# A change to a kernel

A Trainium2 kernel in raw Bass. Each change is traced through the code before it is run; then its result is given, and at the end why.

## The inputs

From the reference program:

~~~python
kernel_name = 'mk_sandwich_d1_jaxref_r4_d12b7d'
~~~

The reference program's inputs, by name, type and shape:

~~~text
L0_attn_query: float32 [8, 1024, 256]
L0_attn_mask: int32 [2, 512]
L0_attn_q_w: float32 [256, 256]
L0_attn_q_b: float32 [256]
L0_attn_k_w: float32 [256, 256]
L0_attn_k_b: float32 [256]
L0_attn_v_w: float32 [256, 256]
L0_attn_v_b: float32 [256]
L0_attn_out_w: float32 [256, 256]
L0_attn_out_b: float32 [256]
L0_ffn_gate_w: float32 [16, 256]
L0_ffn_w_gate: float32 [16, 256, 128]
L0_ffn_w_up: float32 [16, 256, 128]
L0_ffn_w_down: float32 [16, 128, 256]
L0_ffn_sw_gate: float32 [256, 128]
L0_ffn_sw_up: float32 [256, 128]
L0_ffn_sw_down: float32 [128, 256]
~~~

## The kernel

This version passes the check below. Parts that the changes do not touch are left out, as marked.

~~~python
import concourse.bass as bass
from concourse import mybir
from contextlib import ExitStack
BATCHES, SEQ, D = 8, 1024, 256
HEADS = 16
DH = D // HEADS
CH = 128
CHUNKS = SEQ // CH
HALF = SEQ // 2
HC = HALF // CH
KD = D // 128
QUADS = HEADS // 4
STEPS = 2 * QUADS
UNITS = STEPS * CHUNKS
RING = 3
VW = 2 * DH
EXPERTS, HID, TOPK = 16, 128, 8
ALL_E = EXPERTS + 1
TOKENS = BATCHES * SEQ
GROUP = 512
GROUPS = TOKENS // GROUP
EPS = 1e-5
RSQRT_SEED = 0x5F3759DF
F32 = mybir.dt.float32
F32R = mybir.dt.float32r
I32 = mybir.dt.int32
ALU = mybir.AluOpType
ACT = mybir.ActivationFunctionType
AX_X = mybir.AxisListType.X
PARTS = [(0, 0), (1, 0), (0, 1)]
JOBS = {
    23: ("XT", 1, 0, None), 24: ("XT", 1, 1, None), 27: ("XT", 1, 2, None), 28: ("XT", 1, 3, None),
}
for _s in range(STEPS):
    JOBS[8 * _s + 1] = ("SH", 0, _s + 1, None)
for _kind, _off, _i, _at in (
        ("OP", -1, 0, (5, 6, 7, 8)), ("OP", -1, 2, (15, 16, 20, 21)),
        ("QK", 1, 0, (29, 30, 31, 32, 35, 36, 37, 38)), ("V", 1, 0, (39, 40, 43, 44, 45, 46, 47, 48)),
        ("QK", 1, 4, (51, 52, 53, 54, 55, 56, 59, 60))):
    for _n, _u in enumerate(_at):
        JOBS[_u] = (_kind, _off, _i + _n // 2, _n % 2)
X_STATS = {0: 0, 2: 1, 5: 2, 6: 3, 7: 4, 8: 5, 9: 6, 10: 7}
A_STATS = {14: (0, 0), 15: (0, 1), 17: (0, 2), 20: (0, 3), 30: (1, 0), 32: (1, 1), 36: (1, 2), 38: (1, 3)}
SPLITS = {35: (0, 0, 0), 43: (0, 1, 0), 62: (0, 0, 1), 11: (-1, 1, 1)}
RECIPS = {27: (0, 0, 0), 34: (0, 1, 0), 58: (0, 0, 1), 3: (-1, 1, 1)}
SEEDS = {16: "x", 21: "a0", 40: "a1"}
FIRST_JOBS = [("XT", i) for i in range(4)] + [("QK", i) for i in range(8)]
PER_BATCH = {"XT": 4, "QK": 8, "V": 4, "SH": 8, "OP": 4}
def skipped(job, first, last):
    kind, off, i, part = job
    return off == -1 and first or off == 1 and last or last and kind == "SH" and i == STEPS
def wait_apart(engine, semaphore, value, passed):
    engine.wait_ge(semaphore, value)
    engine.sem_inc(passed, 1)
def attention_stage(nc, x, x1, wq, wk, wv, wo, biases, ob, ident_dram):
    xv = x.rearrange("(n p) d -> p n d", p=CH)
    x1v = x1.rearrange("(n p) d -> p n d", p=CH)
    ctx = ExitStack()
    with ctx:
        def sb(name, shape, dt=F32):
            return ctx.enter_context(nc.sbuf_tensor(name, shape, dt))
        def pb(name, shape):
            return ctx.enter_context(nc.psum_tensor(name, shape, F32))
        def sem(name):
            return ctx.enter_context(nc.semaphore(name))
# ... lines 66 to 72 left out
        qk_parts = sb("qk_parts", [128, 4, SEQ], F32R)
        probs_both = sb("probs", [128, 2, 4, HALF])
        first_parts = probs_both[:, :, :, :].rearrange("p i (a b) h -> p (i a) (b h)", a=2).bitcast(F32R)
        def projected(B, m):
            return first_parts if isinstance(B, int) and B == 0 and m == 1 else qk_parts
        def half_of(B, i, w):
            half, n = i // 2 % 2, i % 2
            return projected(B, i // 4)[:, 2 * n + w, half * HALF:(half + 1) * HALF]
        qk_stack = [sb(f"qk_stack{q}", [128, 2, 2, SEQ], F32R) for q in range(QUADS)]
        q_stack = [[qk_stack[q][:, p, 0, :] for p in range(2)] for q in range(QUADS)]
        k_stack = [[qk_stack[q][:, p, 1, :] for p in range(2)] for q in range(QUADS)]
        v_stage = sb("v_stage", [128, CHUNKS, HEADS, DH])
        v_quad = [sb(f"v_quad{q}", [128, CHUNKS, 4 * VW]) for q in range(QUADS)]
        probs = [probs_both[:, i, :, :] for i in range(2)]
        score_max = [sb(f"score_max{f}", [128, 4 * HC, 2]) for f in range(2)]
        row_max = sb("row_max", [128, 4 * HC])
        shift_row = [sb(f"shift_row{f}", [4 * HC, CH], F32R) for f in range(2)]
        o_sb = sb("o_sb", [128, HALF])
        o_part = [sb(f"o_part{f}", [128, HALF]) for f in range(2)]
        sum_part = [sb(f"sum_part{f}", [128, HALF]) for f in range(2)]
        cT = [[sb(f"cT_hi{f}", [128, KD, HALF], F32R), sb(f"cT_lo{f}", [128, KD, HALF], F32R)] for f in range(2)]
        attn_out = [sb(f"attn_out{f}", [128, HC, D]) for f in range(2)]
        x_res = sb("x_res", [128, HC, D])
        stats = sb("stats", [128, CHUNKS, 6])
        stats_a = [sb(f"stats_a{f}", [128, HC, 6]) for f in range(2)]
        scaled = x_res[:, 0:KD, :]
        mv_x = sb("mv_x", [128, CHUNKS, 2])
        mv_a = [sb(f"mv_a{f}", [128, HC, 2]) for f in range(2)]
        rstd_x = sb("rstd_x", [128, CHUNKS])
        rstd_a = [sb(f"rstd_a{f}", [128, HC]) for f in range(2)]
        newton = sb("newton", [128, CHUNKS])
        newton_a = [sb(f"newton_a{f}", [128, HC]) for f in range(2)]
        var_x = sb("var_x", [128, CHUNKS])
        var_a = [sb(f"var_a{f}", [128, HC]) for f in range(2)]
        w_raw = {n: probs[0][:, i, :].rearrange("p (k d) -> p k d", k=KD) for i, n in enumerate("qkvo")}
        st_bank = [pb(f"st_bank{i}", [128, HALF]) for i in range(RING)]
        sm_bank = [pb(f"sm_bank{i}", [128, HALF]) for i in range(RING)]
        o_bank = pb("o_bank", [128, HALF])
        job_bank = pb("job_bank", [128, 512])
        first_bank = [job_bank, o_bank]
        passed = {e: sem(f"passed_{e}") for e in ("dve", "pool", "sp")}
        const_loaded = sem("const_loaded")
        stacks_set = sem("stacks_set")
# ... lines 116 to 124 left out
        op_biased = sem("op_biased")
        mean_a_ready = sem("mean_a_ready")
        res_loaded = sem("res_loaded")
        x1_ready = sem("x1_ready")
        pool_chain = sem("pool_chain")
        x1_stored = sem("x1_stored")
        stack_loaded = [sem(f"stack_loaded{q}") for q in range(QUADS)]
        v_copied = sem("v_copied")
        st_ready = sem("st_ready")
        exp_done = sem("exp_done")
        pv_done = sem("pv_done")
        smax_ready = sem("smax_ready")
        smax_read = sem("smax_read")
        row_max_ready = sem("row_max_ready")
        gathered = sem("gathered")
        recip_ready = sem("recip_ready")
        divided = sem("divided")
        ctx_hi = sem("ctx_hi")
        ctx_split = sem("ctx_split")
        shift_loaded = sem("shift_loaded")
        o_stored = sem("o_stored")
        job_ready = {k: sem(f"{k}_ready") for k in PER_BATCH}
        job_read = {k: sem(f"{k}_read") for k in PER_BATCH}
        job_hi = {k: sem(f"{k}_hi") for k in ("XT", "QK")}
        seed_order = [("x", 0), ("x", 1)]
        for B in range(BATCHES):
            seed_order += ([("x", B + 2)] if B + 2 < BATCHES else []) + [("a0", B), ("a1", B)]
        def seed_no(chain, B):
            return seed_order.index((chain, B))
        def nth(kind, B, i):
            return B * PER_BATCH[kind] + (i + 1)
        GATHER_INC = 16 * 2 * 4
        def split_no(B, f, k):
            return 4 * B + 2 * k + f
        STACK_INC = 16 * (4 * 3 + 2)
        block = ctx.enter_context(nc.Block())
        @block.sync
        def _(sp):
# ... lines 163 to 169 left out
            def load_x(B):
                wait_apart(sp, job_ready["XT"], nth("XT", B - 1, 3), passed["sp"])
                sp.dma_start(x_in[:, :, :], xv[:, bass.ds(B * CHUNKS, CHUNKS), :]).then_inc(x_loaded, 16)
# ... lines 173 to 186 left out
            def load_shift(B, s):
                q, f = (s // 2) % QUADS, s % 2
                sp.wait_ge(job_read["SH"], nth("SH", B, s))
                for j in range(4):
                    row = 64 * (j % 2) + 32
                    sp.dma_start(q_stack[q][j // 2][row:row + 1, f * HALF:(f + 1) * HALF].bitcast(F32),
                                 shift_row[f][HC * j:HC * (j + 1), :].bitcast(F32)).then_inc(shift_loaded, 16)
            def gather(B, s):
                q, f = s // 2, s % 2
                if q % 2 == 0 and B + q > 0:
                    sp.wait_ge(ctx_split, split_no(B, f, 0) + 1 if q else split_no(B - 1, f, 1) + 1)
                sp.wait_ge(o_stored, STEPS * B + s + 1)
                for j in range(4):
                    to = 64 * (q % 2) + DH * j
                    sp.dma_start(o_part[f][to:to + DH, :], o_sb[32 * j:32 * j + DH, :]).then_inc(gathered, 16)
                    sp.dma_start(sum_part[f][to:to + DH, :], o_sb[32 * j + DH:32 * j + 2 * DH, :]).then_inc(gathered, 16)
            def load_residual(B, f):
                wait_apart(sp, x1_stored, 16 * (2 * B + f + 1), passed["sp"])
                sp.dma_start(x_res[:, :, :], xv[:, bass.ds(B * CHUNKS + f * HC, HC), :]).then_inc(res_loaded, 16)
            def store_x1(B, f):
                wait_apart(sp, x1_ready, 2 * B + f + 2, passed["sp"])
                sp.dma_start(x1v[:, bass.ds(B * CHUNKS + f * HC, HC), :], x_res[:, :, :]).then_inc(x1_stored, 16)
# ... lines 209 to 215 left out
            def batch(b, first, last, next_last):
                if not first:
                    gather(b - 1, 7)
                    load_residual(b - 1, 0)
                load_shift(b, 1)
                if not first:
                    load_stack(b, 2, False)
                    load_stack(b, 3, False)
                for s in range(3):
                    gather(b, s)
                    load_shift(b, s + 2)
                if not first:
                    store_x1(b - 1, 0)
                    load_residual(b - 1, 1)
                if not (last or next_last):
                    load_x(b + 2)
                gather(b, 3)
                load_shift(b, 5)
                if not last:
                    load_stack(b + 1, 0, False)
                gather(b, 4)
                load_shift(b, 6)
                if not first:
                    store_x1(b - 1, 1)
                if not last:
                    load_stack(b + 1, 1, False)
                gather(b, 5)
                load_shift(b, 7)
                gather(b, 6)
                if not last:
                    load_shift(b, 8)
# ... lines 247 to 255 left out
        def _(pe):
            mm = nc.tensor.matmul
            before = []
            def st(U, s, kc, j, new_step):
                q, f, p, e, tile = s // 2, s % 2, j // 2, j % 2, 4 * U + j
                if new_step is not None:
                    pe.wait_ge(shift_loaded, 64 * (new_step + 1))
                if tile >= RING:
                    pe.wait_ge(exp_done, tile - RING + 1)
                rows = slice(64 * e, 64 * e + 64)
                mm(st_bank[tile % RING][:, :], k_stack[q][p][rows, kc * CH:(kc + 1) * CH],
                   q_stack[q][p][rows, f * HALF:(f + 1) * HALF], start=True, stop=True).then_inc(st_ready, 1)
            def smax(S, s, kc, half, e):
                q, f = s // 2, s % 2
                p, c = kc // HC, kc % HC
                tok = f * HALF + c * CH
                n = 32 * S + 4 * kc + 2 * half + e
                if n >= RING:
                    pe.wait_ge(smax_read, n - RING + 1)
                rows = slice(64 * e, 64 * e + 64)
                mm(sm_bank[n % RING][:, :], q_stack[q][p][rows, tok:tok + CH],
                   k_stack[q][p][rows, half * HALF:(half + 1) * HALF], start=True, stop=True).then_inc(smax_ready, 1)
            def pv(U, S, s, kc):
                q = s // 2
                if kc == 0 and not (isinstance(S, int) and S == 0):
                    pe.wait_ge(o_stored, S)
                pe.wait_ge(exp_done, 4 * U + 4)
                for j in range(4):
                    last = mm(o_bank[32 * j:32 * j + 32, :], v_quad[q][:, kc, VW * j:VW * j + 32],
                              probs[0 if kc % 2 == 0 else 1][:, j, :], start=(kc == 0), stop=(kc == CHUNKS - 1))
                last.then_inc(pv_done, 1)
            def job(kind, B, i, part=None, job_bank=job_bank, banks=1):
                if part != 1:
                    if len(before) == banks:
                        k0, B0, i0 = before.pop(0)
                        pe.wait_ge(job_read[k0], nth(k0, B0, i0))
                    before.append((kind, B, i))
                parts = (0, 1) if part is None else (part,)
                if kind == "XT":
                    half, k = i // 2, i % 2
                    pe.wait_ge(x_normed, B * CHUNKS + HC * (half + 1))
                    for c in range(HC):
                        last = nc.tensor.transpose(job_bank[:, c * CH:(c + 1) * CH],
                                                   x_in[:, half * HC + c, k * 128:(k + 1) * 128], ident[:, :])
                elif kind == "QK":
                    m, half, n = i // 4, i // 2 % 2, "qk"[i % 2]
                    if part != 1:
                        pe.wait_ge(job_read["XT"], nth("XT", B, 2 * half + 1))
                    for k in parts:
                        for t, (a, w) in enumerate(PARTS):
                            last = mm(job_bank[:, :], w_parts[n][w][:, k, m * 128:(m + 1) * 128],
                                      xT[a][:, k, half * HALF:(half + 1) * HALF],
                                      start=(k == 0 and t == 0), stop=(k == KD - 1 and t == len(PARTS) - 1))
                elif kind == "V":
                    if part != 1:
                        pe.wait_ge(job_read["XT"], nth("XT", B, 3))
                    steps = [(k, a, w) for k in range(KD) for a, w in PARTS]
                    for c in [2 * i + n for n in parts]:
                        for t, (k, a, w) in enumerate(steps):
                            last = mm(job_bank[:, (c % 2) * D:(c % 2 + 1) * D], xT[a][:, k, c * CH:(c + 1) * CH],
                                      w_parts["v"][w][:, k, :], start=(t == 0), stop=(t == len(steps) - 1))
                elif kind == "SH":
                    pe.wait_ge(row_max_ready, nth("SH", B, i))
                    last = nc.tensor.transpose(job_bank[0:4 * HC, 0:CH], row_max[:, :], ident[:, :])
                else:
                    f, h = i // 2, i % 2
                    if part != 1:
                        pe.wait_ge(ctx_split, split_no(B, f, 1) + 1)
                    steps = [(k, a, w) for k in range(KD) for a, w in PARTS]
                    for c in [2 * h + n for n in parts]:
                        for t, (k, a, w) in enumerate(steps):
                            last = mm(job_bank[:, (c % 2) * D:(c % 2 + 1) * D], cT[f][a][:, k, c * CH:(c + 1) * CH],
                                      w_parts["o"][w][:, k, :], start=(t == 0), stop=(t == len(steps) - 1))
                if part != 0:
                    last.then_inc(job_ready[kind], 1)
# ... lines 331 to 348 left out
            def batch(b, first, last):
                for u in range(UNITS):
                    s, kc = u // CHUNKS, u % CHUNKS
                    U, S = UNITS * b + u, STEPS * b + s
                    maxima = s + 2 < STEPS or not last
                    if kc == 0 and s % 2 == 0:
                        if maxima:
                            B2 = b if s < 6 else b + 1
                            pe.wait_ge(stack_loaded[(s // 2 + 1) % QUADS], STACK_INC * (B2 + 1))
                        pe.wait_ge(v_copied, QUADS * b + s // 2 + 1)
                    def maximum(half, e):
                        if maxima:
                            smax(S + 2, (s + 2) % STEPS, kc, half, e)
                    def scores(j):
                        if u + 1 < UNITS:
                            st(U + 1, (u + 1) // CHUNKS, (u + 1) % CHUNKS, j, S + 1 if kc == CHUNKS - 1 else None)
                        elif not last:
                            st(U + 1, 0, 0, j, S + 1)
                    if u == 0 and first:
                        st(U, s, kc, 3, None)
                    scores(0)
                    scores(1)
                    maximum(0, 0)
                    pv(U, S, s, kc)
                    maximum(0, 1)
                    scores(2)
                    maximum(1, 0)
                    scores(3)
                    if u in JOBS and not skipped(JOBS[u], first, last):
                        kind, off, i, part = JOBS[u]
                        job(kind, b + off, i, part)
                    maximum(1, 1)
# ... lines 381 to 385 left out
        def _(act):
            def job(kind, B, i, job_bank=job_bank):
                act.wait_ge(job_ready[kind], nth(kind, B, i))
                if kind == "XT":
                    half, k = i // 2, i % 2
                    if not (isinstance(B, int) and B == 0):
                        act.wait_ge(job_ready["V"], nth("V", B - 1, 3))
                    nc.scalar.activation(xT[0][:, k, half * HALF:(half + 1) * HALF], job_bank[:, :],
                                         ACT.Identity).then_inc(job_hi["XT"], 1)
                elif kind == "QK":
                    m, n = i // 4, i % 2
                    if B > 0 and i % 4 == 0:
                        for q in ((2, 3) if m == 0 else (0, 1)):
                            act.wait_ge(stack_loaded[q], STACK_INC * (B + m))
                    nc.scalar.activation(half_of(B, i, 0), job_bank[:, :],
                                         ACT.Identity, bias=bias[:, n, m:m + 1]).then_inc(job_hi["QK"], 1)
                elif kind == "V":
                    if i == 0 and not (isinstance(B, int) and B == 0):
                        act.wait_ge(v_copied, QUADS * B)
                    nc.scalar.activation(v_stage[:, 2 * i:2 * i + 2, :, :],
                                         job_bank[:, :].rearrange("p (c h d) -> p c h d", c=2, h=HEADS),
                                         ACT.Copy).then_inc(job_read["V"], 1)
                elif kind == "OP":
                    f, h = i // 2, i % 2
                    if h == 0 and B > 0:
                        act.wait_ge(x1_ready, 2 * B + f)
                    nc.scalar.activation(attn_out[f][:, 2 * h:2 * h + 2, :],
                                         job_bank[:, :].rearrange("p (c d) -> p c d", c=2),
                                         ACT.Copy).then_inc(job_read["OP"], 1)
# ... lines 415 to 420 left out
            def store_o(S):
                act.wait_ge(pv_done, CHUNKS * S)
                if S > 1:
                    act.wait_ge(gathered, GATHER_INC * (S - 1))
                nc.scalar.activation(o_sb[:, :], o_bank[:, :], ACT.Copy).then_inc(o_stored, 1)
            def split_hi(B, f, k):
                act.wait_ge(divided, split_no(B, f, k) + 1)
                if B > 0:
                    act.wait_ge(job_ready["OP"], nth("OP", B - 1, 2 * f + 1))
                nc.scalar.activation(cT[f][0][:, k, :], o_part[f][:, :], ACT.Identity,
                                     bias=bias[:, 2, k:k + 1]).then_inc(ctx_hi, 1)
            def batch(b, first, last):
                for u in range(UNITS):
                    s, kc = u // CHUNKS, u % CHUNKS
                    U, S = UNITS * b + u, STEPS * b + s
                    for j in range(4):
                        act.wait_ge(st_ready, 4 * U + j + 1)
                        if j == 0 and U == 0:
                            act.wait_ge(stack_loaded[2], STACK_INC)
                            act.wait_ge(stack_loaded[3], STACK_INC)
                        if j == 0 and U >= 2:
                            act.wait_ge(pv_done, U - 1)
                        nc.scalar.activation(probs[kc % 2][:, j, :], st_bank[(4 * U + j) % RING][:, :],
                                             ACT.Exp).then_inc(exp_done, 1)
                    if kc == 0 and not (first and s == 0):
                        store_o(S)
                    if u - 1 in JOBS and not skipped(JOBS[u - 1], first, last):
                        kind, off, i, part = JOBS[u - 1]
                        if kind in ("XT", "QK", "V", "OP") and part != 0:
                            job(kind, b + off, i)
                    if u in SPLITS and not (first and SPLITS[u][0]):
                        off, f, k = SPLITS[u]
                        split_hi(b + off, f, k)
            for b in range(BATCHES):
                batch(b, b == 0, b == BATCHES - 1)
            store_o(STEPS * BATCHES)
            job("OP", BATCHES - 1, 0)
            job("OP", BATCHES - 1, 1)
            split_hi(BATCHES - 1, 1, 1)
            job("OP", BATCHES - 1, 2)
            job("OP", BATCHES - 1, 3)
        @block.vector
        def _(dve):
            v = nc.vector
            def ln_x_stats(B, c):
                if c == 0:
                    dve.wait_ge(x_loaded, 16 * (B + 1))
                    if B > 0:
                        dve.wait_ge(x_normed, CHUNKS * B)
                v.bn_stats(stats[:, c, :], x_in[:, c, :]).then_inc(stats_x_done, 1)
            def ln_x_aggr(B, c):
                wait_apart(dve, stats_x_done, CHUNKS * B + c + 1, passed["dve"])
                v.bn_aggr(mv_x[:, c, :], stats[:, c, :]).then_inc(mean_x_ready, 1)
            def ln_a_stats(B, f, c):
                wait_apart(dve, op_biased, PER_BATCH["OP"] * B + 2 * f + c // 2 + 1, passed["dve"])
                if B > 0 and c == 0:
                    dve.wait_ge(x1_ready, 2 * B + f)
                v.bn_stats(stats_a[f][:, c, :], attn_out[f][:, c, :]).then_inc(stats_a_done, 1)
            def ln_a_aggr(B, f, c):
                wait_apart(dve, stats_a_done, HC * (2 * B + f) + c + 1, passed["dve"])
                v.bn_aggr(mv_a[f][:, c, :], stats_a[f][:, c, :]).then_inc(mean_a_ready, 1)
            def seed(n, var, mv, dst):
                v.tensor_scalar(var, mv, EPS, None, ALU.add).then_inc(seed_chain, 1)
                dve.wait_ge(seed_chain, 3 * n + 1)
                v.tensor_scalar(dst.bitcast(I32), var.bitcast(I32), 1, None,
                                ALU.logical_shift_right).then_inc(seed_chain, 1)
                dve.wait_ge(seed_chain, 3 * n + 2)
                v.tensor_scalar(dst.bitcast(I32), dst.bitcast(I32), -1, RSQRT_SEED, ALU.mult,
                                ALU.add).then_inc(seed_chain, 1)
            def seed_x(B):
                dve.wait_ge(mean_x_ready, CHUNKS * (B + 1))
                seed(seed_no("x", B), var_x[:, :], mv_x[:, :, 1], rstd_x[:, :])
            def seed_a(B, f):
                dve.wait_ge(mean_a_ready, HC * (2 * B + f + 1))
                seed(seed_no(f"a{f}", B), var_a[f][:, :], mv_a[f][:, :, 1], rstd_a[f][:, :])
            def reduce(S, s, kc, half):
                f = s % 2
                p, c = kc // HC, kc % HC
                for e in range(2):
                    n = 32 * S + 4 * kc + 2 * half + e
                    dve.wait_ge(smax_ready, n + 1)
                    v.reduce_max(score_max[f][:, HC * (2 * p + e) + c, half:half + 1], sm_bank[n % RING][:, :],
                                 AX_X).then_inc(smax_read, 1)
            def combine_maxima(S, f):
                dve.wait_ge(smax_read, 32 * (S + 1))
                if not (isinstance(S, int) and S == 0):
                    dve.wait_ge(job_ready["SH"], S)
                v.tensor_tensor(row_max[:, :], score_max[f][:, :, 0], score_max[f][:, :, 1],
                                ALU.max).then_inc(row_max_ready, 1)
            def job(kind, B, i, job_bank=job_bank):
                if kind in ("XT", "QK"):
                    dve.wait_ge(job_hi[kind], nth(kind, B, i))
                    if kind == "XT":
                        half, k = i // 2, i % 2
                        at = (slice(None), k, slice(half * HALF, (half + 1) * HALF))
                        v.tensor_tensor(xT[1][at], job_bank[:, :], xT[0][at].bitcast(F32),
                                        ALU.subtract).then_inc(job_read[kind], 1)
                    else:
                        m, n = i // 4, i % 2
                        v.scalar_tensor_tensor(half_of(B, i, 1), job_bank[:, :], bias[:, n, m:m + 1],
                                               half_of(B, i, 0).bitcast(F32), ALU.add,
                                               ALU.subtract).then_inc(job_read[kind], 1)
                    return
                if kind in ("V", "OP"):
                    return
                dve.wait_ge(job_ready[kind], nth(kind, B, i))
                if kind == "SH":
                    f = i % 2
                    S = STEPS * B + i
                    if not (isinstance(S, int) and S < 2):
                        dve.wait_ge(shift_loaded, 64 * (S - 1))
                    v.tensor_scalar(shift_row[f][:, :], job_bank[0:4 * HC, 0:CH], -1.0, None,
                                    ALU.mult).then_inc(job_read["SH"], 1)
            def sum_recip(B, f, k):
                dve.wait_ge(gathered, GATHER_INC * (STEPS * B + 4 * k + 2 + f + 1))
                v.reciprocal(sum_part[f][:, :], sum_part[f][:, :]).then_inc(recip_ready, 1)
            def split_lo(B, f, k):
                dve.wait_ge(ctx_hi, split_no(B, f, k) + 1)
                v.scalar_tensor_tensor(cT[f][1][:, k, :], o_part[f][:, :], bias[:, 2, k:k + 1],
                                       cT[f][0][:, k, :].bitcast(F32), ALU.add, ALU.subtract).then_inc(ctx_split, 1)
            for c in range(CHUNKS):
                ln_x_stats(0, c)
            for c in range(CHUNKS):
                ln_x_aggr(0, c)
            seed_x(0)
            dve.wait_ge(const_loaded, 16 * 8)
            v.tensor_scalar(scaled[:, :, :], w_raw["q"], DH ** -0.5, None, ALU.mult).then_inc(weights_split, 1)
            v.tensor_scalar(bias[:, 0, :], bias_raw[:, 0, :], DH ** -0.5, None, ALU.mult).then_inc(bias_set, 1)
            v.tensor_copy(bias[:, 1:3, :], bias_raw[:, 1:3, :]).then_inc(bias_set, 1)
            dve.wait_ge(bias_set, 2)
            dve.wait_ge(weights_split, 1)
# ... lines 552 to 554 left out
            for i, n in enumerate("qkvo"):
                dve.wait_ge(weights_split, 2 + i)
                v.tensor_tensor(w_parts[n][1][:, :, :], raw[n], w_parts[n][0][:, :, :].bitcast(F32),
                                ALU.subtract).then_inc(weights_split, 1)
            for n, (kind, i) in enumerate(FIRST_JOBS):
                job(kind, 0, i, first_bank[n % 2])
# ... lines 561 to 567 left out
            def batch(b, first, last):
                for u in range(UNITS):
                    s, kc = u // CHUNKS, u % CHUNKS
                    S = STEPS * b + s
                    maxima = s + 2 < STEPS or not last
                    if kc == 0 and not (last and s == STEPS - 1):
                        combine_maxima(S + 1, (s + 1) % 2)
                    if u - 1 in JOBS and not skipped(JOBS[u - 1], first, last):
                        kind, off, i, part = JOBS[u - 1]
                        if part != 0:
                            job(kind, b + off, i)
                    if maxima:
                        reduce(S + 2, (s + 2) % STEPS, kc, 0)
                    if u in SPLITS and not (first and SPLITS[u][0]):
                        off, f, k = SPLITS[u]
                        split_lo(b + off, f, k)
                    if u in RECIPS and not (first and RECIPS[u][0]):
                        off, f, k = RECIPS[u]
                        sum_recip(b + off, f, k)
                    if not last and u in X_STATS:
                        ln_x_stats(b + 1, X_STATS[u])
                    if not first and u in A_STATS:
                        ln_a_stats(b - 1, *A_STATS[u])
                    if u in SEEDS:
                        if SEEDS[u] == "x":
                            if not last:
                                seed_x(b + 1)
                        elif not first:
                            seed_a(b - 1, int(SEEDS[u][1]))
                    if maxima:
                        reduce(S + 2, (s + 2) % STEPS, kc, 1)
                    if not last and u in X_STATS:
                        ln_x_aggr(b + 1, X_STATS[u])
                    if not first and u in A_STATS:
                        ln_a_aggr(b - 1, *A_STATS[u])
            for b in range(BATCHES):
                batch(b, b == 0, b == BATCHES - 1)
            sum_recip(BATCHES - 1, 1, 1)
            for f in range(2):
                if f == 1:
                    split_lo(BATCHES - 1, 1, 1)
                for c in range(HC):
                    ln_a_stats(BATCHES - 1, f, c)
                for c in range(HC):
                    ln_a_aggr(BATCHES - 1, f, c)
                seed_a(BATCHES - 1, f)
        @block.gpsimd
        def _(pool):
            g = nc.gpsimd
            def set_stacks(q):
                g.memset(v_quad[q][:, :, :], 1.0).then_inc(stacks_set, 1)
                for p in range(2):
                    g.memset(q_stack[q][p][:, :].bitcast(F32), 0.0).then_inc(stacks_set, 1)
                    g.memset(k_stack[q][p][:, :].bitcast(F32), 1.0).then_inc(stacks_set, 1)
            def rsqrt(n, dst, var, tmp):
                wait_apart(pool, seed_chain, 3 * (n + 1), passed["pool"])
                for i in range(3):
                    if i:
                        pool.wait_ge(rstd_chain, 12 * n + 4 * i)
                    g.tensor_tensor(tmp, dst, dst, ALU.mult).then_inc(rstd_chain, 1)
                    pool.wait_ge(rstd_chain, 12 * n + 4 * i + 1)
                    g.tensor_tensor(tmp, tmp, var, ALU.mult).then_inc(rstd_chain, 1)
                    pool.wait_ge(rstd_chain, 12 * n + 4 * i + 2)
                    g.tensor_scalar(tmp, tmp, -0.5, 1.5, ALU.mult, ALU.add).then_inc(rstd_chain, 1)
                    pool.wait_ge(rstd_chain, 12 * n + 4 * i + 3)
                    g.tensor_tensor(dst, dst, tmp, ALU.mult).then_inc(rstd_chain, 1)
                wait_apart(pool, rstd_chain, 12 * (n + 1), passed["pool"])
            def norm_x(B):
                rsqrt(seed_no("x", B), rstd_x[:, :], var_x[:, :], newton[:, :])
                for c in range(CHUNKS):
                    g.tensor_scalar(x_in[:, c, :], x_in[:, c, :], mv_x[:, c, 0:1], rstd_x[:, c:c + 1],
                                    ALU.subtract, ALU.mult).then_inc(x_normed, 1)
            def add_bias(B, f):
                for h in range(2):
                    wait_apart(pool, job_read["OP"], nth("OP", B, 2 * f + h), passed["pool"])
                    at = attn_out[f][:, 2 * h:2 * h + 2, :]
                    g.tensor_tensor(at, at, out_bias[:, :, :], ALU.add).then_inc(op_biased, 1)
            def divide(B, f, k):
                wait_apart(pool, recip_ready, split_no(B, f, k) + 1, passed["pool"])
                g.tensor_tensor(o_part[f][:, :], o_part[f][:, :], sum_part[f][:, :], ALU.mult).then_inc(divided, 1)
            def copy_v(B, q, first):
                wait_apart(pool, job_read["V"], nth("V", B, 3), passed["pool"])
                if not first:
                    wait_apart(pool, pv_done, UNITS * (B - 1) + 16 * (q + 1), passed["pool"])
                g.tensor_copy(v_quad[q][:, :, :].rearrange("p c (h w) -> p c h w", h=4)[:, :, :, 0:DH],
                              v_stage[:, :, 4 * q:4 * q + 4, :]).then_inc(v_copied, 1)
            def residual(B, f):
                H = 2 * B + f
                rsqrt(seed_no(f"a{f}", B), rstd_a[f][:, :], var_a[f][:, :], newton_a[f][:, :])
                for c in range(HC):
                    g.tensor_scalar(attn_out[f][:, c, :], attn_out[f][:, c, :], mv_a[f][:, c, 0:1], rstd_a[f][:, c:c + 1],
                                    ALU.subtract, ALU.mult).then_inc(pool_chain, 1)
                wait_apart(pool, res_loaded, 16 * (H + 1), passed["pool"])
                wait_apart(pool, pool_chain, HC * (H + 1), passed["pool"])
                g.tensor_tensor(x_res[:, :, :], attn_out[f][:, :, :], x_res[:, :, :], ALU.add).then_inc(x1_ready, 1)
            pool.sem_inc(x1_ready, 1)
            set_stacks(0)
            norm_x(0)
            for q in range(1, QUADS):
                set_stacks(q)
            wait_apart(pool, stacks_set, 5 * QUADS, passed["pool"])
            for q in range(3):
                copy_v(0, q, True)
            def batch(b, first, last):
                copy_v(b, 3, first)
                if not first:
                    divide(b - 1, 1, 1)
                    add_bias(b - 1, 0)
                if not last:
                    norm_x(b + 1)
                if not first:
                    residual(b - 1, 0)
                    add_bias(b - 1, 1)
                divide(b, 0, 0)
                divide(b, 1, 0)
                if not first:
                    residual(b - 1, 1)
                if not last:
                    for q in range(3):
                        copy_v(b + 1, q, False)
                divide(b, 0, 1)
# ... lines 689 to 694 left out
def expert_stage(nc, x1, out, comb_dram, gate_w, w_gate, w_up, w_down, sw_gate, sw_up, sw_down, ident_dram):
    x1v = x1.rearrange("(n p) d -> p n d", p=CH)
    outv = out.rearrange("(n p) d -> p n d", p=CH)
    GC = GROUP // CH
    WC = 3 * D
    ctx = ExitStack()
    with ctx:
        def sb(name, shape, dt=F32):
            return ctx.enter_context(nc.sbuf_tensor(name, shape, dt))
        def pb(name, shape):
            return ctx.enter_context(nc.psum_tensor(name, shape, F32))
        def sem(name):
            return ctx.enter_context(nc.semaphore(name))
# ... lines 708 to 751 left out
        S = {n: sem(n) for n in names}
        w_loaded = [sem(f"w_loaded{i}") for i in range(2)]
        cb_loaded = [sem(f"cb_loaded{i}") for i in range(4)]
        passed = {e: sem(f"f_passed_{e}") for e in ("dve", "pool", "sp")}
        block = ctx.enter_context(nc.Block())
        INTERLEAVE = 4
        def lg4(part):
            return job_bank[:, 0:GC * 2 * EXPERTS].rearrange("p (c w e) -> p c w e", c=GC, w=2)[:, :, part, :]
        LN = GC + 12
        ROUTE = 1 + 2 * GC + 4
# ... lines 762 to 776 left out
            def load_x(g):
                sp.dma_start(x_in[:, :, :], x1v[:, bass.ds(g * GC, GC), :]).then_inc(S["f_x_loaded"], 16)
            def store_comb(g):
                wait_apart(sp, S["cbT_read"], g + 1, passed["sp"])
                sp.dma_start(comb_dram[:, bass.ds(g * GROUP, GROUP)], combT[:, :]).then_inc(S["comb_stored"], 16)
            def load_cb(g, e):
                if e == 0:
                    wait_apart(sp, S["comb_stored"], 16 * (g + 1), passed["sp"])
                n = EXPERTS * g + e
                if not (isinstance(n, int) and n < 4):
                    wait_apart(sp, S["h_done"], n - 3, passed["sp"])
                sp.dma_start(cb[e % 4][:, :],
                             comb_dram[e, bass.ds(g * GROUP, GROUP)].partition_broadcast(128)).then_inc(cb_loaded[e % 4], 16)
            def load_res(g):
                wait_apart(sp, S["out_stored"], 16 * (g + 1), passed["sp"])
                sp.dma_start(x_res[:, :, :], x1v[:, bass.ds(g * GC, GC), :]).then_inc(S["f_res_loaded"], 16)
            def store_out(g):
                wait_apart(sp, S["out_ready"], g + 2, passed["sp"])
                sp.dma_start(outv[:, bass.ds(g * GC, GC), :], x_res[:, :, :]).then_inc(S["out_stored"], 16)
# ... lines 796 to 829 left out
        def _(pe):
            mm = nc.tensor.matmul
            before = []
            READ = {"XT": "xT_read", "LG": "lg_read", "CB": "cbT_read", "GT": "gT_read"}
            NTH = {"XT": KD, "LG": 1, "CB": 1, "GT": KD}
            def take_bank(kind, g, i):
                if before:
                    k0, g0, i0 = before.pop()
                    pe.wait_ge(S[READ[k0]], NTH[k0] * g0 + i0 + 1)
                before.append((kind, g, i))
            def xt(g, par, k):
                take_bank("XT", g, k)
                pe.wait_ge(S["f_x_normed"], GC * (g + 1))
                for c in range(GC):
                    last = nc.tensor.transpose(job_bank[:, c * CH:(c + 1) * CH], x_in[:, c, k * 128:(k + 1) * 128], ident[:, :])
                last.then_inc(S["xT_ready"], 1)
# ... lines 846 to 860 left out
            def cbt(g):
                take_bank("CB", g, 0)
                pe.wait_ge(S["route_chain"], ROUTE * (g + 1))
                for c in range(GC):
                    last = nc.tensor.transpose(job_bank[0:EXPERTS, c * CH:(c + 1) * CH], comb[:, c, :], ident[:, :])
                last.then_inc(S["cbT_ready"], 1)
# ... lines 867 to 924 left out
        def _(act):
            a_ = nc.scalar.activation
            def split_hi(e):
                act.wait_ge(w_loaded[e % 2], 48 * (e // 2 + 1))
                a_(w[0][:, e, :], w_raw[e % 2][:, :], ACT.Copy).then_inc(S["w_hi_ready"], 1)
            def xt_hi(g, par, k):
                act.wait_ge(S["xT_ready"], KD * g + k + 1)
                if not (isinstance(g, int) and g < 2):
                    act.wait_ge(S["gu_ready"], ALL_E * (g - 1))
                a_(xT[par][0][:, k, :], job_bank[:, :], ACT.Identity).then_inc(S["xT_hi_ready"], 1)
            def squares(g, c):
                act.wait_ge(S["f_x_normed"], GC * (g + 1))
                if c == 0 and not (isinstance(g, int) and g == 0):
                    act.wait_ge(S["norm_chain"], 12 * g)
                n = GC * g + c
                if not (isinstance(n, int) and n == 0):
                    act.wait_ge(S["sq_ready"], n)
                a_(x_sq[:, :], x_in[:, c, :], ACT.Square, accum_out=n2[:, c:c + 1]).then_inc(S["sq_ready"], 1)
            def small_logits(g):
                act.wait_ge(S["lg_ready"], g + 1)
                if g > 0:
                    act.wait_ge(S["lg_summed"], g)
                a_(lg_small[:, :, :], lg4(1), ACT.Copy).then_inc(S["lg_small_read"], 1)
            def tanh(g):
                act.wait_ge(S["lg_read"], g + 1)
                if not (isinstance(g, int) and g == 0):
                    act.wait_ge(S["route_chain"], ROUTE * g)
                a_(scores[:, :, :], logits[:, :, :], ACT.Tanh, scale=0.5).then_inc(S["tanh_ready"], 1)
            def silu(g, par, e):
                n = ALL_E * g + e
                act.wait_ge(S["gu_ready"], n + 1)
                if not (isinstance(n, int) and n < 2):
                    act.wait_ge(S["gated_done"], n - 1)
                i = (e + par) % 2
                a_(gate_act[i][:, :], g_bank[i][:, :], ACT.Silu).then_inc(S["silu_done"], 1)
            def h_hi(g, par, e):
                n = ALL_E * g + e
                if e < EXPERTS:
                    act.wait_ge(S["h_done"], EXPERTS * g + e + 1)
                else:
                    act.wait_ge(S["gated_done"], n + 1)
                if not (isinstance(n, int) and n < 2):
                    act.wait_ge(S["down_done"], n - 1)
                i = (e + par) % 2
                a_(h[i][0][:, :], h32[i][:, :], ACT.Copy).then_inc(S["h_hi_done"], 1)
            def store_y(g):
                act.wait_ge(S["down_done"], ALL_E * (g + 1))
                act.wait_ge(S["out_ready"], g + 1)
                for i in range(2):
                    a_(y[:, 2 * i:2 * i + 2, :], y_bank[:, 2 * i:2 * i + 2, :], ACT.Copy).then_inc(S["y_stored"], 1)
# ... lines 975 to 1009 left out
        def _(dve):
            v = nc.vector
            def split_lo(e):
                dve.wait_ge(S["w_hi_ready"], e + 1)
                v.tensor_tensor(w[1][:, e, :], w_raw[e % 2][:, :], w[0][:, e, :].bitcast(F32),
                                ALU.subtract).then_inc(S["w_split"], 1)
            def rsqrt_step(n, dst, var_, source, guard, tmp, chain, base):
                if not (isinstance(base, int) and base + n == 0):
# ... lines 1018 to 1031 left out
            def ln_stats(g, first_group, chunks):
                dve.wait_ge(S["f_x_loaded"], 16 * (g + 1))
                if not first_group:
                    dve.wait_ge(S["f_x_normed"], GC * g)
                for c in chunks:
                    v.bn_stats(stats[:, c, :], x_in[:, c, :]).then_inc(S["ln_chain"], 1)
                for c in chunks:
                    wait_apart(dve, S["ln_chain"], LN * g + c + 1, passed["dve"])
                    v.bn_aggr(mv[:, c, :], stats[:, c, :]).then_inc(S["f_mean_ready"], 1)
            def ln_rstd(g, n):
                if n == 0:
                    dve.wait_ge(S["f_mean_ready"], GC * (g + 1))
                rsqrt_step(n, rstd[:, :], var[:, :], mv[:, :, 1], (EPS, ALU.add), newton[:, :],
                           S["ln_chain"], LN * g + GC)
            def norm_step(g, n):
                if n == 0:
                    dve.wait_ge(S["sq_ready"], GC * (g + 1))
                    if not (isinstance(g, int) and g == 0):
                        dve.wait_ge(S["lg_read"], g)
                rsqrt_step(n, rnorm[:, :, 0], n2[:, :], n2[:, :], (1e-24, ALU.max), newton_n[:, :],
                           S["norm_chain"], 12 * g)
            def xt_lo(g, par, k):
                dve.wait_ge(S["xT_hi_ready"], KD * g + k + 1)
                v.tensor_tensor(xT[par][1][:, k, :], job_bank[:, :], xT[par][0][:, k, :].bitcast(F32),
                                ALU.subtract).then_inc(S["xT_read"], 1)
            def sum_logits(g):
                dve.wait_ge(S["lg_small_read"], g + 1)
                if g > 0:
                    dve.wait_ge(S["tanh_ready"], g)
                v.tensor_tensor(logits[:, :, :], lg4(0), lg_small[:, :, :], ALU.add).then_inc(S["lg_summed"], 1)
            def scale_logits(g):
                dve.wait_ge(S["norm_chain"], 12 * (g + 1))
                dve.wait_ge(S["lg_summed"], g + 1)
                v.tensor_tensor(logits[:, :, :], logits[:, :, :], rnorm[:, :, :].to_broadcast([128, GC, EXPERTS]),
                                ALU.mult).then_inc(S["lg_read"], 1)
            def route_step(g, n):
                chain, base = S["route_chain"], ROUTE * g
# ... lines 1069 to 1091 left out
            def cbt_copy(g):
                dve.wait_ge(S["cbT_ready"], g + 1)
                if not (isinstance(g, int) and g == 0):
                    dve.wait_ge(S["comb_stored"], 16 * g)
                v.tensor_copy(combT[:, :], job_bank[0:EXPERTS, :]).then_inc(S["cbT_read"], 1)
            def gate(g, par, e):
# ... lines 1098 to 1102 left out
                if e < EXPERTS:
                    if not (isinstance(n, int) and n == 0):
                        dve.wait_ge(S["h_done"], EXPERTS * g + e)
                    v.tensor_tensor(gated[:, :], gate_act[i][:, :], u_bank[i][:, :], ALU.mult).then_inc(S["gated_done"], 1)
                    dve.wait_ge(S["gated_done"], n + 1)
                    dve.wait_ge(cb_loaded[e % 4], 16 * (EXPERTS // 4 * g + e // 4 + 1))
                    v.tensor_tensor(h32[i][:, :], gated[:, :], cb[e % 4][:, :], ALU.mult).then_inc(S["h_done"], 1)
                else:
                    v.tensor_tensor(h32[i][:, :], gate_act[i][:, :], u_bank[i][:, :], ALU.mult).then_inc(S["gated_done"], 1)
            def h_lo(g, par, e):
                n = ALL_E * g + e
                i = (e + par) % 2
                dve.wait_ge(S["h_hi_done"], n + 1)
                v.tensor_tensor(h[i][1][:, :], h32[i][:, :], h[i][0][:, :].bitcast(F32),
                                ALU.subtract).then_inc(S["h_ready"], 1)
            def y_stats(g, chunks):
                dve.wait_ge(S["y_stored"], 2 * (g + 1))
                for c in chunks:
                    v.bn_stats(stats_y[:, c, :], y[:, c, :]).then_inc(S["y_chain"], 1)
                for c in chunks:
                    wait_apart(dve, S["y_chain"], LN * g + c + 1, passed["dve"])
                    v.bn_aggr(mv_y[:, c, :], stats_y[:, c, :]).then_inc(S["y_mean_ready"], 1)
            def y_rstd(g, n):
                if n == 0:
                    dve.wait_ge(S["y_mean_ready"], GC * (g + 1))
                rsqrt_step(n, rstd_y[:, :], var_y[:, :], mv_y[:, :, 1], (EPS, ALU.add), newton_y[:, :],
                           S["y_chain"], LN * g + GC)
# ... lines 1130 to 1136 left out
            dve.wait_ge(S["gate_chain"], 12)
            v.tensor_scalar(gate_unit[:, :], gate_raw[:, :], gate_n[:, 1:2], None, ALU.mult).then_inc(S["gate_ready"], 1)
            for k in range(KD):
                dve.wait_ge(S["gT_hi"], k + 1)
                v.tensor_tensor(gT[1][:, k, :], job_bank[:, 0:EXPERTS], gT[0][:, k, :].bitcast(F32),
                                ALU.subtract).then_inc(S["gT_read"], 1)
            for n in range(12):
                norm_step(0, n)
# ... lines 1145 to 1190 left out
        @block.gpsimd
        def _(pool):
            gp = nc.gpsimd
            def norm_x(g):
                wait_apart(pool, S["ln_chain"], LN * (g + 1), passed["pool"])
                for c in range(GC):
                    gp.tensor_scalar(x_in[:, c, :], x_in[:, c, :], mv[:, c, 0:1], rstd[:, c:c + 1],
                                     ALU.subtract, ALU.mult).then_inc(S["f_x_normed"], 1)
            def finish(g):
                wait_apart(pool, S["y_chain"], LN * (g + 1), passed["pool"])
                for c in range(GC):
                    gp.tensor_scalar(y[:, c, :], y[:, c, :], mv_y[:, c, 0:1], rstd_y[:, c:c + 1],
                                     ALU.subtract, ALU.mult).then_inc(S["y_normed"], 1)
                wait_apart(pool, S["f_res_loaded"], 16 * (g + 1), passed["pool"])
                wait_apart(pool, S["y_normed"], GC * (g + 1), passed["pool"])
                gp.tensor_tensor(x_res[:, :, :], y[:, :, :], x_res[:, :, :], ALU.add).then_inc(S["out_ready"], 1)
            pool.sem_inc(S["out_ready"], 1)
            norm_x(0)
            def group(g, first, last):
                if not last:
                    norm_x(g + 1)
                if not first:
                    finish(g - 1)
# ... lines 1214 to 1216 left out
def kernel(**inputs):
# ... lines 1218 to 1232 left out
    t = {n: nc.dram_tensor(f"in_{n}", v.shape, mybir.dt.from_np(v.dtype), kind="ExternalInput").ap() for n, v in laid.items()}
    out = nc.dram_tensor("out", (TOKENS, D), F32, kind="ExternalOutput").ap()
    x1 = nc.dram_tensor("x1", (TOKENS, D), F32).ap()
    comb_dram = nc.dram_tensor("comb_dram", (EXPERTS, TOKENS), F32).ap()
# ... lines 1237 to 1242 left out
~~~

## The check

Each version is built for the chip and then run in the instruction-level simulator with its race detector on. The run must end, and the outputs must be finite and agree with the reference within bounds. A version can fail by a data race, a semaphore race, a deadlock, NaN or inf, wrong values, a read of memory that it has not written, or a refusal by the build. The simulator fills memory that was never written with NaN and refuses most reads of bytes that still belong to an earlier tile.

## Change 1, to the kernel above

~~~diff
--- before.py
+++ after.py
@@ -21,6 +21,7 @@
 GROUPS = TOKENS // GROUP
 EPS = 1e-5
 RSQRT_SEED = 0x5F3759DF
+RECIP_SEED = 0x7EF311C7
 F32 = mybir.dt.float32
 F32R = mybir.dt.float32r
 I32 = mybir.dt.int32
@@ -41,8 +42,8 @@
         JOBS[_u] = (_kind, _off, _i + _n // 2, _n % 2)
 X_STATS = {0: 0, 2: 1, 5: 2, 6: 3, 7: 4, 8: 5, 9: 6, 10: 7}
 A_STATS = {14: (0, 0), 15: (0, 1), 17: (0, 2), 20: (0, 3), 30: (1, 0), 32: (1, 1), 36: (1, 2), 38: (1, 3)}
-SPLITS = {35: (0, 0, 0), 43: (0, 1, 0), 62: (0, 0, 1), 11: (-1, 1, 1)}
-RECIPS = {27: (0, 0, 0), 34: (0, 1, 0), 58: (0, 0, 1), 3: (-1, 1, 1)}
+SPLITS = {39: (0, 0, 0), 46: (0, 1, 0), 3: (-1, 0, 1), 11: (-1, 1, 1)}
+RECIPS = {27: (0, 0, 0), 35: (0, 1, 0), 59: (0, 0, 1), 4: (-1, 1, 1)}
 SEEDS = {16: "x", 21: "a0", 40: "a1"}
 FIRST_JOBS = [("XT", i) for i in range(4)] + [("QK", i) for i in range(8)]
 PER_BATCH = {"XT": 4, "QK": 8, "V": 4, "SH": 8, "OP": 4}
@@ -90,6 +91,9 @@
         o_sb = sb("o_sb", [128, HALF])
         o_part = [sb(f"o_part{f}", [128, HALF]) for f in range(2)]
         sum_part = [sb(f"sum_part{f}", [128, HALF]) for f in range(2)]
+        recip = sb("recip", [128, HALF])
+        recip_tmp = sb("recip_tmp", [128, HALF])
+        two = sb("two", [128, 1])
         cT = [[sb(f"cT_hi{f}", [128, KD, HALF], F32R), sb(f"cT_lo{f}", [128, KD, HALF], F32R)] for f in range(2)]
         attn_out = [sb(f"attn_out{f}", [128, HC, D]) for f in range(2)]
         x_res = sb("x_res", [128, HC, D])
@@ -137,7 +141,9 @@
         smax_read = sem("smax_read")
         row_max_ready = sem("row_max_ready")
         gathered = sem("gathered")
-        recip_ready = sem("recip_ready")
+        recip_begun = sem("recip_begun")
+        recip_chain = sem("recip_chain")
+        two_set = sem("two_set")
         divided = sem("divided")
         ctx_hi = sem("ctx_hi")
         ctx_split = sem("ctx_split")
@@ -533,7 +539,14 @@
                                     ALU.mult).then_inc(job_read["SH"], 1)
             def sum_recip(B, f, k):
                 dve.wait_ge(gathered, GATHER_INC * (STEPS * B + 4 * k + 2 + f + 1))
-                v.reciprocal(sum_part[f][:, :], sum_part[f][:, :]).then_inc(recip_ready, 1)
+                n = split_no(B, f, k)
+                if n:
+                    dve.wait_ge(divided, n)
+                if n + 1 < split_no(BATCHES, 0, 0):
+                    v.tensor_scalar(recip[:, :].bitcast(I32), sum_part[f][:, :].bitcast(I32), -1, RECIP_SEED,
+                                    ALU.mult, ALU.add).then_inc(recip_begun, 1)
+                else:
+                    v.reciprocal(recip[:, :], sum_part[f][:, :]).then_inc(recip_begun, 1)
             def split_lo(B, f, k):
                 dve.wait_ge(ctx_hi, split_no(B, f, k) + 1)
                 v.scalar_tensor_tensor(cT[f][1][:, k, :], o_part[f][:, :], bias[:, 2, k:k + 1],
@@ -643,8 +656,20 @@
                     at = attn_out[f][:, 2 * h:2 * h + 2, :]
                     g.tensor_tensor(at, at, out_bias[:, :, :], ALU.add).then_inc(op_biased, 1)
             def divide(B, f, k):
-                wait_apart(pool, recip_ready, split_no(B, f, k) + 1, passed["pool"])
-                g.tensor_tensor(o_part[f][:, :], o_part[f][:, :], sum_part[f][:, :], ALU.mult).then_inc(divided, 1)
+                n = split_no(B, f, k)
+                wait_apart(pool, recip_begun, n + 1, passed["pool"])
+                if n + 1 < split_no(BATCHES, 0, 0):
+                    for i in range(3):
+                        if i:
+                            pool.wait_ge(recip_chain, 9 * n + 3 * i)
+                        g.tensor_tensor(recip_tmp[:, :], sum_part[f][:, :], recip[:, :], ALU.mult).then_inc(recip_chain, 1)
+                        pool.wait_ge(recip_chain, 9 * n + 3 * i + 1)
+                        g.tensor_tensor(recip_tmp[:, :], two[:, :].to_broadcast([128, HALF]), recip_tmp[:, :],
+                                        ALU.subtract).then_inc(recip_chain, 1)
+                        pool.wait_ge(recip_chain, 9 * n + 3 * i + 2)
+                        g.tensor_tensor(recip[:, :], recip[:, :], recip_tmp[:, :], ALU.mult).then_inc(recip_chain, 1)
+                    wait_apart(pool, recip_chain, 9 * (n + 1), passed["pool"])
+                g.tensor_tensor(o_part[f][:, :], o_part[f][:, :], recip[:, :], ALU.mult).then_inc(divided, 1)
             def copy_v(B, q, first):
                 wait_apart(pool, job_read["V"], nth("V", B, 3), passed["pool"])
                 if not first:
@@ -661,6 +686,8 @@
                 wait_apart(pool, pool_chain, HC * (H + 1), passed["pool"])
                 g.tensor_tensor(x_res[:, :, :], attn_out[f][:, :, :], x_res[:, :, :], ALU.add).then_inc(x1_ready, 1)
             pool.sem_inc(x1_ready, 1)
+            g.memset(two[:, :], 2.0).then_inc(two_set, 1)
+            wait_apart(pool, two_set, 1, passed["pool"])
             set_stacks(0)
             norm_x(0)
             for q in range(1, QUADS):
~~~

### Trace

1. Hunks in order.
   - `RECIP_SEED` is added.
   - `SPLITS` drops units 35, 43, 62 and holds 39, 46, 3, 11. `(0, 0, 1)` at 62 becomes `(-1, 0, 1)` at 3. `RECIPS` moves to 27, 35, 59, 4.
   - `recip`, `recip_tmp` [128,512] fp32 and `two` [128,1] are allocated in SBUF.
   - Semaphore `recip_ready` goes; `recip_begun`, `recip_chain`, `two_set` come.
   - `sum_recip` (Vector) writes `recip` instead of `sum_part[f]`, after a wait on `divided`.
   - `divide` (Pool) runs three Newton rounds on `recip`, then multiplies `o_part[f]`.
   - Pool sets `two` before `set_stacks(0)`.

2. Space. The printed SBUF tensors come to about 160 KiB: `qk_parts` 16384, `probs` 16384, the stacks 65536, `v_stage` 8192, `v_quad` 16384, `cT` 16384, `attn_out` 8192, `x_res`, `o_part`, `sum_part` 4096 each, `o_sb` 2048, plus small ones. The growth is 2048 + 2048 + 4 bytes. `x_in`, `xT`, `w_parts` and others are declared in omitted lines, so the total cannot be formed exactly. With their evident shapes (8192, 16384, 16384, and about 2.5 KiB of others) it comes near 207 KiB against about 208 KiB usable. This is tight, but nothing printed exceeds the limit.

3. Legality. All operands of Pool's `divide` (`sum_part`, `o_part`, `recip`, `recip_tmp`, `two`) lie in SBUF; the Trainium skill's GPSIMD reference bars only PSUM. The int32 `tensor_scalar` with -1 and a constant has the same form as `seed`, and its rounding in fp32 only disturbs a seed that three Newton rounds refine. The broadcast of `two` has extents [128,512], matching the other operands. Its `memset` is waited on through `two_set` >= 1 before any `divide`.

4. Is the shared `recip` overwritten too early? The number is `n = 4B + 2k + f`. Vector order in batch b is unit 4: 4b-1, unit 27: 4b, unit 35: 4b+1, unit 59: 4b+2. Pool order is `divide(b - 1, 1, 1)`, `(b,0,0)`, `(b,1,0)`, `(b,0,1)`: the same sequence. `dve.wait_ge(divided, n)` holds the write n until the final multiply n-1 has finished. That closes the reuse.

5. Chain counts. For n=0, round 0 brings `recip_chain` to 1, 2, 3. Round 1 waits for 3 and ends at 6, round 2 waits for 6 and ends at 9, and the last wait is `9 * (n + 1)` = 9. For n=30, 31 < 32 takes Newton on both engines and ends at 279. For n=31, 32 < 32 is false on both sides: Vector writes a true reciprocal and Pool skips the rounds. The branches agree, and no wait expects 288.

6. Does `gather` overwrite `sum_part` while Pool reads it? For a new k, `gather` waits on `ctx_split` for the previous value. `split_lo` follows `ctx_hi`, `split_hi` follows `divided`, and `divided` follows all Newton reads. The chain closes that.

7. Does a moved wait block a middle batch, b=3?
   - Vector unit 4 needs gather (2,7) and `divided` >= 11. Pool's `divide(2,0,1)` has n=10 and sits at the end of its batch 2, behind `copy_v(3, q)`, which needs `pv_done` only up to 176. It can finish.
   - ACT unit 3 `split_hi(2,0,1)` waits `divided` >= 11, and Vector unit 3 supplies `ctx_split` = 11. PE's `OP` job at unit 5 waits `split_no(2,0,1)+1` = 11, which is met.
   - Unit 35 waits `divided` >= 13 from `divide(3,0,0)`. Before it Pool needs x seeds at unit 16, a0 seeds at unit 21, and `OP` results by unit 21; all lie earlier.
   - Units 39 and 46 follow their reciprocals at 27 and 35. Unit 59 needs gather (3,6), whose output is stored at unit 56.
   Middle batches advance.

8. First batch: entries with offset -1 are skipped, so units 39 and 46 alone give `ctx_split` = 2. Each later batch adds four: units 3, 11, 39, 46. After batch 7 the count is 2 + 7·4 = 30.

9. Last batch: who splits (7, 0, 1)? Formerly unit 62 did this within batch 7. Now `3: (-1, 0, 1)` covers B = b-1 for b = 1..7, so only B = 0..6. The ACT tail is unchanged: `store_o`, `job("OP", BATCHES - 1, 0)`, `job("OP", BATCHES - 1, 1)`, then `split_hi(BATCHES - 1, 1, 1)`. The Vector tail has only `split_lo(BATCHES - 1, 1, 1)`, under `if f == 1`. No printed line issues `split_hi` or `split_lo` for (7, 0, 1).

10. Following the consequence. PE's `OP` job for B=7, i=0 waits `ctx_split >= split_no(7, 0, 1) + 1` = 31, while the count stands at 30. PE's final calls are in omitted lines, but its `job` is the only printed source of `job_ready["OP"]`, and ACT waits for `nth("OP", 7, 0)` = 29. Batches 0 to 6 supply only 28. ACT therefore stops before `split_hi(7,1,1)`.

11. Can Vector supply the 31st increment first? Its tail runs `sum_recip(7,1,1)`: `divided` >= 31 is met by `divide(7,0,1)`, n=30. Then, for f=0, `ln_a_stats` waits `op_biased` >= 29. That comes from Pool's `add_bias(7,0)` after `job_read["OP"]` 29, which comes from the blocked ACT job. `split_lo(7,1,1)` lies behind it and also needs `ctx_hi` = 32, while ACT has made only 30. PE, ACT, Vector and Pool all stand still.

12. Ranking. No earlier race appeared on `recip`, `sum_part` or `cT`; the space estimate stays tight but unproven. The missing split of the final batch is independent of schedule: seven full batches and the units of the last run, then the tail waits for a `ctx_split` increment that has no issuer. The forecast is a deadlock in the attention stage's tail.

Verdict before the run: it deadlocks (chance of passing: 4 in 100).

### Result

The version deadlocked.

~~~text
DeadlockException: Deadlock detected!
simulate(): machine quiescent with 29 timeline(s) still parked — deadlock:
  core 0 I-14485: parked on SemWait { wait: SyncWait { sync_type: semaphore, id: 137, ant_name: Some("ctx_split"), wait_mode: sem_ge_imm, wait_value: Some(31), wait_reg: None }, receive_overhead_ns: 29 }
  core 0 I-1609: parked on SemWait { wait: SyncWait { sync_type: semaphore, id: 117, ant_name: Some("x1_ready"), wait_mode: sem_ge_imm, wait_value: Some(16), wait_reg: None }, receive_overhead_ns: 0 }
  core 0 I-19816: parked on SemWait { wait: SyncWait { sync_type: semaphore, id: 144, ant_name: Some("OP_ready"), wait_mode: sem_ge_imm, wait_value: Some(29), wait_reg: None }, receive_overhead_ns: 4 }
  core 0 I-25424: parked on SemWait { wait: SyncWait { sync_type: semaphore, id: 114, ant_name: Some("op_biased"), wait_mode: sem_ge_imm, wait_value: Some(29), wait_reg: None }, receive_overhead_ns: 11 }
  core 0 I-27221: parked on SemWait
~~~

## Trying a fix

Steps 9 to 11 found this fault. The message's `ctx_split` 31 is PE's wait, `OP_ready` 29 is ACT's and `op_biased` 29 is Vector's. Both tails must issue split (7, 0, 1), number 30, before the output jobs and before split 31.

~~~diff
--- before.py
+++ after.py
@@ -461,4 +461,5 @@
                 batch(b, b == 0, b == BATCHES - 1)
             store_o(STEPS * BATCHES)
+            split_hi(BATCHES - 1, 0, 1)
             job("OP", BATCHES - 1, 0)
             job("OP", BATCHES - 1, 1)
@@ -616,4 +617,5 @@
             for b in range(BATCHES):
                 batch(b, b == 0, b == BATCHES - 1)
+            split_lo(BATCHES - 1, 0, 1)
             sum_recip(BATCHES - 1, 1, 1)
             for f in range(2):
~~~

ACT's new call needs `divided` >= 31, which unit 59 and `divide(7, 0, 1)` supply without the tail. It brings `ctx_hi` to 31, and Vector then brings `ctx_split` to 31, so PE's job can start. The last pair brings both counts to 32. No space is added. The left-out PE and SP tails remain a small risk, as does a fault later in the run that the deadlock hid. Chance of passing: 90 in 100.

The patched version passed the check.

The run confirms that the two missing calls were the whole fault that this check sees; no second fault lay behind the deadlock, and the patched version was not run on a chip. The patch cures the fault: it adds the missing work and no further order, and it gives up no part of the change. Placing ACT's call after the first two `OP` jobs would not do, since those jobs need this split. The left-out PE and SP tails, named as a risk, held. The run tested both hunks together, so neither is proven alone.

## Why change 1 failed

The rule that decides the case comes from the code: a wait for a count needs that many increments from instructions that are issued before it can be met. Before the change, unit 62 of batch 7 did this split inside the batch, so the tails had only `(BATCHES - 1, 1, 1)` to finish. A chip would hang too: the Trainium skill's page on debugging hangs lists unsatisfiable semaphore waits as a cause.

The trace in hindsight. The forecast of a deadlock was right. Steps 8 to 11 decided it, and they hold. Step 10 rested on left-out lines for PE's final calls, which the message bears out through its wait on `ctx_split`. Step 11 names Pool's `add_bias(7,0)`, whose tail call is left out too, so that Pool stands still there is likely rather than shown. Step 2's total used guessed shapes. The patched version keeps the three new buffers and passes, so the build's space and the simulator's view of the shared `recip` are settled, not the chip's behaviour.

To carry over. When an entry of a per-batch schedule table is moved to the next batch with offset -1, check that the tail of every engine that follows the table issues it for the last batch, and total the semaphore's increments against its last wait.
